# A change to a kernel

A Trainium2 kernel in raw Bass. Each change is traced through the code before it is run; then its result is given, and at the end why.

## The inputs

The reference program's inputs, by name, type and shape:

~~~text
x: float32 [64, 32, 256]
ctx_1024: float32 [64, 257, 256]
L0_xattn_Wq: float32 [256, 256]
L0_xattn_bq: float32 [256]
L0_xattn_Aq: float32 [8, 256]
L0_xattn_Bq: float32 [256, 8]
L0_xattn_Wk: float32 [256, 256]
L0_xattn_bk: float32 [256]
L0_xattn_Ak: float32 [8, 256]
L0_xattn_Bk: float32 [256, 8]
L0_xattn_Wv: float32 [256, 256]
L0_xattn_bv: float32 [256]
L0_xattn_Av: float32 [8, 256]
L0_xattn_Bv: float32 [256, 8]
L0_xattn_Wo: float32 [256, 256]
L0_xattn_bo: float32 [256]
L0_xattn_Ao: float32 [8, 256]
L0_xattn_Bo: float32 [256, 8]
L0_attn_ln1_g: float32 [256]
L0_attn_ln1_b: float32 [256]
L0_attn_ln2_g: float32 [256]
L0_attn_ln2_b: float32 [256]
L0_attn_tm_mu_k: float32 [256]
L0_attn_tm_mu_v: float32 [256]
L0_attn_tm_mu_r: float32 [256]
L0_attn_time_decay: float32 [256]
L0_attn_time_first: float32 [256]
L0_attn_Wk: float32 [256, 256]
L0_attn_Wv: float32 [256, 256]
L0_attn_Wr: float32 [256, 256]
L0_attn_Wo: float32 [256, 256]
L0_attn_router_w: float32 [256, 8]
L0_attn_cm_mu_k: float32 [8, 256]
L0_attn_cm_mu_r: float32 [8, 256]
L0_attn_eWk: float32 [8, 256, 512]
L0_attn_eWv: float32 [8, 512, 256]
L0_attn_eWr: float32 [8, 256, 256]
L0_ffn_w1s: float32 [256, 1024]
L0_ffn_w2s: float32 [256, 1024]
L0_ffn_w3s: float32 [1024, 256]
L0_ffn_W1: float32 [8, 256, 1024]
L0_ffn_W2: float32 [8, 256, 1024]
L0_ffn_W3: float32 [8, 1024, 256]
L0_ffn_Wg: float32 [256, 8]
~~~

## The kernel

This version passes the check below. Parts that the changes do not touch are left out, as marked.

~~~python
from contextlib import ExitStack
import concourse.bass as bass
from concourse import mybir
P = 128
F32 = mybir.dt.float32
BF16 = mybir.dt.bfloat16
I32 = mybir.dt.int32
U32 = mybir.dt.uint32
ALU = mybir.AluOpType
ACT = mybir.ActivationFunctionType
AX = mybir.AxisListType.X
EPS = 1e-5
# ... lines 13 to 16 left out
def need(eng, sem, value):
    if not isinstance(value, int) or value > 0:
        eng.wait_ge(sem, value)
EARLY = 2 + 2 + 2 * 256
LATE = 2 * 8 + 6 + 12 + 32 + 2 * 256
def perceiver_block(nc, x_in, ctx_n, ctx_t, w_att, lora, early_in, late_in, w_mix,
                    w_moe, w1s, w2s, w3s, W1, W2, W3, Wg, out):
    BATCH, S, D = x_in.shape
    KD = D // P
    G = BATCH * S // P
    BG = P // S
    TC = 2
    TL = TC * P + 1
    KW = TL + S
    R = lora.shape[0]
    E = Wg.shape[1]
# ... lines 33 to 36 left out
    TOK = BATCH * S
    SP1 = S + 1
# ... lines 39 to 42 left out
    with cx, nc.allow_non_contiguous_dma(reason="per-channel vectors, one element a partition"):
        def sb(name, shape, dt=F32, where=cx):
            return where.enter_context(nc.sbuf_tensor(name, shape, dt))
# ... lines 46 to 57 left out
        a_x2 = sb("a_x2", [P, G, D])
        xz = sb("xz", [P, G, D])
        iota_e = sb("iota_e", [P, E])
        tile_lo = sb("tile_lo", [P, G])
        NT1 = (2 * TOK - E) // P + E
        iota_t = sb("iota_t", [P, NT1])
        ws12 = a_x2[:].rearrange("p c d -> p (c d)").rearrange("p (i k h) -> p i k h", i=2, k=KD)
        r2_w = sb("r2_w", [P, KD, E])
        before_m = sb("before_m", [P, P], BF16)
        ones_m = sb("ones_m", [P, P], BF16)
        ones_e = sb("ones_e", [P, E])
        logits2, hot2 = sb("logits2", [P, G, E]), sb("hot2", [P, G, E])
        top2, at2 = sb("top2", [P, 2, 8]), sb("at2", [P, G, 8], U32)
        mask2 = sb("mask2", [P, G, E], BF16)
# ... lines 72 to 81 stand in the diff
        gate = sb("gate", [P, 2, G])
        t_w = sb("t_w", [P, 4, KD, D])
        ws3 = t_w[:].rearrange("p i k d -> p (i k d)").rearrange("p (f d) -> p f d", d=D)
        late = sb("late", [P, LATE])
        r_w = late[:, 0:16].rearrange("p (k e) -> p k e", e=E)
        mu = late[:, 16:22].rearrange("p (i k) -> p i k", k=KD)
        g1, b1, wd, u_c, g2_c, b2_c = (late[:, 22 + 2 * i:24 + 2 * i] for i in range(6))
        cm_mu = late[:, 34:34 + 2 * E * KD].rearrange("p (i e k) -> p i e k", i=2, k=KD)
        g2, b2 = (late[:, 66 + D * i:66 + D * (i + 1)] for i in range(2))
        wexp = sb("wexp", [P, KD])
        wneg = sb("wneg", [P, KD])
        e_room = sb("e_room", [P, KD])
        e_top = sb("e_top", [P, 1])
        r_low = sb("r_low", [P, 1])
        zero_rows = sb("zero_rows", [BATCH, D])
# ... lines 97 to 103 left out
        CAP_T = TOK // P
        T_ROWS = (E * CAP_T + E) * P
        logits = sb("logits", [P, G, E])
        top = sb("top", [P, G, 8])
        top_at = sb("top_at", [P, 2, 8], U32)
        hot = sb("hot", [P, G, 2, E])
        listed = sb("listed", [P, G, 2], U32)
# ... lines 111 to 116 left out
        token = sb("token", [P, G, 2], I32)
        zero_tab = sb("zero_tab", [P, T_ROWS // P * 2], I32)
# ... lines 119 to 124 left out
        expert1, place1 = sb("expert1", [P, NT1], I32), sb("place1", [P, NT1], I32)
        pick = sb("pick", [P, NT1, 2], I32)
# ... lines 127 to 129 left out
        FLOATS_B = 10768
        arena_a = sb("arena_a", [P, FLOATS_A], F32, moe_scope)
        arena_b = sb("arena_b", [P, FLOATS_B], F32, moe_scope)
        class Carve:
            def __init__(self, arena, size, at=0):
                self.arena, self.size, self.at = arena, size, at
            def take(self, *shape):
                n = 1
                for d in shape:
                    n *= d
                lo, self.at = self.at, self.at + n
                assert self.at <= self.size, (self.at, self.size)
                flat = self.arena[:, lo:self.at]
                if len(shape) == 1:
                    return flat
                names = " ".join("abcd"[:len(shape)])
                return flat.rearrange(f"p ({names}) -> p {names}", **{"abcd"[i]: d for i, d in enumerate(shape)})
        N3 = 3
        in_a = Carve(arena_a, FLOATS_A)
        kT = [in_a.take(BG, KD, KW) for _ in range(N3)]
        ctx_sb = in_a.take(N3, BG * TC * D + D)
        KEY_F, VAL_F = BG * KD * KW, BG * TC * D + D
        assert in_a.at == N3 * (KEY_F + VAL_F) and N3 * KEY_F + VAL_F >= E * KD * FK
        early = in_a.take(EARLY)
        bq_c, bk_c = early[:, 0:KD], early[:, KD:2 * KD]
        bv_b, bo_b = early[:, 4:4 + D], early[:, 4 + D:4 + 2 * D]
        hn, v_own, o_nat = (in_a.take(2, D) for _ in range(3))
        hnT, qT, oT = (in_a.take(2, KD, P) for _ in range(3))
        prob = in_a.take(2, KW)
        probT = in_a.take(2, 3, P)
        w_T = in_a.take(4, KD, D)
        lora_sb = Carve(arena_b, FLOATS_B).take(8, D)[0:R]
        EI = 4
        in_b = Carve(arena_b, FLOATS_B)
        z_in = in_b.take(2, D)
        xn = [in_b.take(KD, BG, SP1) for _ in range(2)]
        pp, dk, e1b, e2b, e_in, evb, num, den, rw = (in_b.take(2, D) for _ in range(9))
        aa = in_b.take(2, D)
        z3, ei = in_b.take(2, D), in_b.take(EI, D)
        zT3 = in_b.take(2, KD, P)
        bb, er = in_b.take(D), in_b.take(2, D)
        rise, xm = in_b.take(KD, P), in_b.take(2, 3, KD, P)
        NM = 3
        in_a = Carve(arena_a, FLOATS_A)
        ewk_sb = in_a.take(E, KD * FK)
        ewv_sb = in_a.take(E, FKC * D)
        ewr_sb = xz[:].rearrange("p c d -> p (c d)").rearrange("p (e k) -> p e k", e=E)
        pair, y = in_a.take(NM, 2 * D), in_a.take(NM, D)
        wk_e = in_a.take(2, KD * FK)
        in_b = Carve(arena_b, FLOATS_B)
        prevT, diffT, xk, xr = (in_b.take(2, KD * P) for _ in range(4))
        assert in_b.at <= 4 * D + 2 * KD * BG * SP1 + 2 * D
        h_relu = sb("h_relu", [P, 2, FK], F32, moe_scope)
        hT = sb("hT", [P, 2, FK], F32, moe_scope)
        sig = sb("sig", [P, 2, D], F32, moe_scope)
        scratch = sb("scratch", [P, NT1 * E], F32, moe_scope)
        cmp_eg = scratch[:, 0:E * G].rearrange("p (e g) -> p e g", g=G)
        cmp_te = scratch[:].rearrange("p (t e) -> p t e", e=E)
        hot_moved = scratch[:, 0:2 * G * E].rearrange("p (g e) -> p g e", e=E)
        rows_e = nc.dram_tensor("rows_e", [BATCH * SP1, D], F32)
# ... lines 190 to 196 stand in the diff
            return (sem1(n) for n in names.split())
        ld_w, ld_e, ld_lora, ld_y = sems1("ld_w ld_e ld_lora ld_y")
        X_PARTS = ((0, 1), (1, 4), (4, 8), (8, 12), (12, 16))
        ld_x = [sem1(f"ld_x{i}") for i in range(len(X_PARTS))]
        ld_kt = [sem1(f"ld_kt{i}") for i in range(N3)]
        ld_ctx = [sem1(f"ld_ctx{i}") for i in range(N3)]
        po_id, dv_set, pe_lora, wneg_done, po_mix = sems1("po_id dv_set pe_lora wneg_done po_mix")
        pe_h, pe_q, pe_v, pe_s, pe_pt, pe_o, pe_ot, pe_w = sems1("pe_h pe_q pe_v pe_s pe_pt pe_o pe_ot pe_w")
        dv_st0, dv_xm, dv_v, dv_max, dv_o, dv_x1, dv_st1 = sems1("dv_st0 dv_xm dv_v dv_max dv_o dv_x1 dv_st1")
        ac_hn, ac_a, ac_h, ac_q, ac_exp, ac_pt, ac_ot = sems1("ac_hn ac_a ac_h ac_q ac_exp ac_pt ac_ot")
        po_r0, po_v1, po_r1, po_m1, po_r2, po_xb = sems1("po_r0 po_v1 po_r1 po_m1 po_r2 po_xb")
        ld_moe_r, ld_moe_k, ld_moe_v = sems1("ld_moe_r ld_moe_k ld_moe_v")
        ei_out = [sem1(f"ei_out{i}") for i in range(EI)]
        zero_out, zero_tab_out = sems1("zero_out zero_tab_out")
        pe_z, pe_k, pe_vv, pe_r, pe_x, pe_e, pe_l, pe_rank, pe_tot = sems1(
            "pe_z pe_k pe_vv pe_r pe_x pe_e pe_l pe_rank pe_tot")
        ac_zin, ac_xn, ac_eb, ac_e, ac_er, ac_z3, ac_zT, ac_lg = sems1(
            "ac_zin ac_xn ac_eb ac_e ac_er ac_z3 ac_zT ac_lg")
        dv_dk, dv_aa, dv_ev, dv_den2, dv_rw, dv_x2, dv_mv, dv_mask, dv_prod, dv_slot, dv_map = sems1(
            "dv_dk dv_aa dv_ev dv_den2 dv_rw dv_x2 dv_mv dv_mask dv_prod dv_slot dv_map")
        po_set, po_num, po_r3, po_ei, po_sum, po_tab = sems1(
            "po_set po_num po_r3 po_ei po_sum po_tab")
        m_pa, m_pr, m_ph, m_py, m_ap, m_asig, m_arelu, m_awk = sems1("m_pa m_pr m_ph m_py m_ap m_asig m_arelu m_awk")
        m_dd, m_dx, m_dsq, m_dy, m_mu, m_gap = sems1("m_dd m_dx m_dsq m_dy m_mu m_gap")
        m_got = [sem1(f"m_got{i}") for i in range(NM)]
        m_put = [sem1(f"m_put{i}") for i in range(NM)]
        m_x12, dv_map_a, dv_cnt_a, pe_tot_a, po_tab_a = sems1("m_x12 dv_map_a dv_cnt_a pe_tot_a po_tab_a")
        m_row, m_gate, m_token = sems1("m_row m_gate m_token")
# ... lines 225 to 232 left out
        TA = 9
        PICKED = ((0, 1), (1, 2), (2, 3), (3, 6), (6, TA), (TA, TA + 1), (TA + 1, TA + 2), (TA + 2, TA + 6), (TA + 6, TA + 15), (TA + 15, NT1))
        m_pick = [sem1(f"m_pick{i}") for i in range(len(PICKED))]
# ... lines 236 to 238 left out
        def of_seq(t):
            return t.rearrange("p (j s) -> p j s", s=S)
# ... lines 241 to 244 left out
        def picked_by(n):
            for i, (lo, hi) in enumerate(PICKED):
                if lo <= n < hi:
                    return m_pick[i], 16 * (hi - lo)
# ... lines 249 to 251 left out
        def moe_pick(sp, tiles):
            for n in tiles:
# ... lines 254 to 258 left out
                at = sp.value_load(place1[0:1, n:n + 1], min_val=0, max_val=T_ROWS // P - 1)
                sp.dma_start(pick[:, n], tab_e[bass.ds(at * P, P), :]).then_inc(picked_by(n)[0], 16)
        def moe_pool(pool):
            def gather(n):
# ... lines 263 to 265 left out
                        pool.wait_ge(ei_out[i], OUT_PER * len(range(i, G if n else CUT, EI)))
                if n == 0:
                    pool.wait_ge(zero_out, 16)
                    pool.wait_ge(dv_x1, G)
                e = pool.value_load(expert1[0:1, n:n + 1], min_val=0, max_val=E - 1)
                need(pool, m_dx, n - NM + 1)
                pool.wait_ge(*picked_by(n))
                nc.gpsimd.tensor_copy(mu_e[:, n % NM], cm_mu[:, :, e]).then_inc(m_mu, 1)
                rows = (CUT if n < TA else G) * BG * SP1 - 1
                for i in range(2):
                    nc.gpsimd.indirect_dma_start(out=pair[:, n % NM, i * D:(i + 1) * D], out_offset=None,
                                                 in_=rows_e.ap()[0:rows + 1, :],
                                                 in_offset=bass.IndirectOffsetOnAxis(ap=pick[:, n, i:i + 1], axis=0)
                                                 ).then_inc(m_got[n % NM], 16)
# ... lines 280 to 286 stand in the diff
                    gather(n)
                c = m - TA
                if 0 <= c < G:
                    if c == 0:
                        pool.wait_ge(dv_x2, G)
                        pool.wait_ge(ac_z3, G)
                    nc.gpsimd.tensor_tensor(x1[:, c], x1[:, c], a_x2[:, c], ALU.add).then_inc(m_x12, 1)
                if m == NT1 - NM:
                    second_constants()
            return gather, step
        def moe_tensor(pe):
            def turned(n):
                pe.wait_ge(m_got[n % NM], n // NM * 32 + 32)
                if n == 0:
# ... lines 301 to 317 left out
            def receptance(n):
                mapped(pe, n)
                e = pe.value_load(expert1[0:1, n:n + 1], min_val=0, max_val=E - 1)
# ... lines 321 to 329 left out
            def down(n):
                e = pe.value_load(expert1[0:1, n:n + 1], min_val=0, max_val=E - 1)
# ... lines 332 to 350 left out
        def moe_scalar(act):
            def copies(n):
# ... lines 353 to 361 left out
                e = act.value_load(expert1[0:1, n:n + 1], min_val=0, max_val=E - 1)
# ... lines 363 to 389 left out
        def moe_vector(dve):
            def row_numbers():
# ... lines 392 to 414 left out
                at = listed[:].rearrange("p g k -> p (g k)")
                nc.vector.tensor_tensor(lim_k[:], lim_k[:], at, ALU.is_gt)
# ... lines 417 to 456 left out
        def mix_sync(sp):
# ... lines 458 to 464 left out
            def store_normed(n):
                sp.wait_ge(po_ei, 2 * n + 2)
                for j in range(BG):
                    sp.dma_start(seqs_e[n * BG + j, 1:SP1], ei[j * S:(j + 1) * S, n % EI]).then_inc(ei_out[n % EI], 16)
            load_x(0)
            sp.dma_start(w_T.rearrange("p i k o -> p (i k o)"), w_att).then_inc(ld_w, 16)
            load_keys(0)
            load_x(1)
            load_keys(1)
            sp.dma_start(late[:], late_in).then_inc(ld_y, 16)
            sp.dma_start(t_w[:].rearrange("p i k o -> p (i k o)"), w_mix).then_inc(ld_y, 16)
            load_keys(2)
            load_x(2)
            for s in range(STEPS):
                n, g = s + N3, live(s - LAG - 4)
                if n in (5, 8):
                    load_x(3 if n == 5 else 4)
                if n < G:
                    load_keys(n)
                if s == 2:
# ... lines 485 to 492 stand in the diff
                    moe_pick(sp, range(TA))
            sp.dma_start(r2_w[:], Wg.rearrange("(k p) e -> p k e", p=P)).then_inc(ld_s, 16)
            moe_pick(sp, range(TA, NT1))
            sp.wait_ge(m_x12, G)
            for i, w in enumerate((w1s, w2s)):
                sp.dma_start(ws12[:, i], w.rearrange("(k p) h -> p k h", p=P)).then_inc(ld_s, 16)
            sp.dma_start(ws3, w3s.rearrange("(f p) d -> p f d", p=P)).then_inc(ld_s, 16)
        def mix_pool(pool):
            nc.gpsimd.memset(ident[:], 0.0)
            nc.gpsimd.memset(eps_pow[:], -0.5)
            pool.drain()
            nc.gpsimd.affine_select(out=ident[:], in_=ident[:], compare_op=ALU.not_equal, fill=1.0,
                                    base=0, pattern=[[-1, P]], channel_multiplier=1).then_inc(po_id, 1)
            pool.wait_ge(ld_e, 16)
            def time_mix_constants():
                pool.wait_ge(ld_y, 16 * 2)
                nc.gpsimd.memset(zero_rows[:], 0.0)
                nc.gpsimd.memset(zero_tab[:], 0)
# ... lines 511 to 520 left out
                nc.gpsimd.memset(w_tab[:].rearrange("p k (j s) -> p (k j) s", s=S)[:, :, S - 1:S], NEG).then_inc(po_mix, 1)
            def routing_constants():
# ... lines 523 to 527 left out
                nc.gpsimd.affine_select(out=before_m[:], in_=before_m[:], compare_op=ALU.is_gt, fill=0.0, base=0,
                                        pattern=[[1, P]], channel_multiplier=-1)
                nc.gpsimd.iota(iota_e[:], [[1, E]], base=0, channel_multiplier=0, allow_small_or_imprecise_dtypes=True)
                nc.gpsimd.iota(tile_lo[:], [[P, G]], base=0, channel_multiplier=0, allow_small_or_imprecise_dtypes=True)
                nc.gpsimd.iota(tile_hi[:], [[P, G]], base=P, channel_multiplier=0, allow_small_or_imprecise_dtypes=True)
                nc.gpsimd.memset(taken_a[:], 0.0)
                nc.gpsimd.iota(iota_t[:], [[1, NT1]], base=0, channel_multiplier=0, allow_small_or_imprecise_dtypes=True)
                for j in range(BG):
                    pool.drain()
                    nc.gpsimd.iota(token[j * S:(j + 1) * S], [[BG * SP1, G], [1, 2]], base=j * SP1, channel_multiplier=1)
# ... lines 538 to 541 left out
                nc.gpsimd.memset(dk.rearrange("p r (q s) -> p (r q) s", s=S)[:, :, 0:1], -NEG)
# ... lines 543 to 580 left out
                pool.wait_ge(dv_ev, n + 1)
                nc.gpsimd.tensor_tensor(num[:, n % 2], num[:, n % 2], aa[:, n % 2], ALU.add).then_inc(po_num, 1)
            def normed(n):
                pool.wait_ge(ac_z3, n + 1)
                need(pool, ei_out[n % EI], n // EI * OUT_PER)
                nc.gpsimd.tensor_tensor(ei[:, n % EI], z3[:, n % 2], g2, ALU.mult).then_inc(po_ei, 1)
                pool.wait_ge(po_ei, 2 * n + 1)
                nc.gpsimd.tensor_tensor(ei[:, n % EI], ei[:, n % EI], b2, ALU.add).then_inc(po_ei, 1)
            def count(n):
                pool.wait_ge(dv_mask, n + 1)
                need(pool, pe_rank, n)
                need(pool, po_sum, n)
                if n > CUT:
                    pool.wait_ge(pe_tot_a, 1)
# ... lines 595 to 601 stand in the diff
                                                 out_offset=bass.IndirectOffsetOnAxis(ap=listed[:, n, k:k + 1], axis=0),
                                                 in_=token[:, n], in_offset=None).then_inc(po_tab_a if n < CUT else po_tab, 16)
            gather, moe = moe_pool(pool)
            rstd0(0)
            for s in range(STEPS):
                a, c = live(s), live(s - 2)
                w, x, g, h, i = (live(s - LAG - k) for k in (2, 3, 4, 5, 6))
                if live(s + 1) is not None:
                    rstd0(s + 1)
                if w is not None:
                    numerator(w)
                if i is not None:
                    list_tokens(i)
                if g is not None:
# ... lines 616 to 637 left out
        def mix_tensor(pe):
# ... lines 639 to 701 left out
            def scores(n):
# ... lines 703 to 706 left out
                for k in range(KD):
                    for j in range(BG):
                        last = nc.tensor.matmul(bS[j * S:(j + 1) * S, 0:KW], qT[:, n % 2, k, j * S:(j + 1) * S],
                                                kT[n % N3][:, j, k], start=k == 0, stop=k == KD - 1)
                last.then_inc(pe_s, 1)
            def prob_T(n):
# ... lines 713 to 717 left out
                for j in range(BG):
                    last = nc.tensor.matmul(bPL[j * S:(j + 1) * S, TC * P + j * S:TC * P + (j + 1) * S],
                                            prob[:, n % 2, TL:KW], ident[:, j * S:(j + 1) * S], start=True, stop=True)
# ... lines 721 to 752 left out
            def attended(n):
# ... lines 754 to 759 left out
                for c in range(TC):
                    for j in range(BG):
                        last = nc.tensor.matmul(bXO[j * S:(j + 1) * S, 0:D], probT[:, n % 2, c, j * S:(j + 1) * S],
# ... lines 763 to 1005 left out
        def mix_vector(dve):
# ... lines 1007 to 1038 left out
            def change(n):
# ... lines 1040 to 1042 left out
                now, prev = (xn[n % 2][:, :, :, o:o + S].rearrange("p k j s -> p (k j) s") for o in (1, 0))
                nc.vector.tensor_tensor(of_seq(rise.rearrange("p k t -> p (k t)")), now, prev, ALU.subtract)
            def mixed(n):
                need(dve, pe_r, n - 1)
                for i in range(3):
                    for k in range(KD):
                        last = nc.vector.scalar_tensor_tensor(of_seq(xm[:, n % 2, i, k]), of_seq(rise[:, k]), mu[:, i, k:k + 1],
                                                              xn[n % 2][:, k, :, 0:S], ALU.mult, ALU.add)
# ... lines 1051 to 1055 left out
            def key_rise(n):
                need(dve, ac_e, n - 1)
                nc.vector.tensor_tensor(of_seq(dk[:, n % 2])[:, :, 1:S], of_seq(bK[:, 0:D])[:, :, 1:S],
                                        of_seq(pp[:, n % 2])[:, :, 0:S - 1], ALU.subtract).then_inc(dv_dk, 1)
# ... lines 1060 to 1097 left out
            def one_hot(n):
                nc.vector.tensor_tensor(hot[:, n], iota_e[:].unsqueeze(1).to_broadcast([P, 2, E]),
                                        top_at[:, n % 2, 0:2].unsqueeze(2).to_broadcast([P, 2, E]), ALU.is_equal)
# ... lines 1101 to 1259 left out
        GROUPS = [(0, 1), (1, 2)] + [(c, c + 2) for c in range(2, G, 2)]
        NGR = len(GROUPS)
        NT2 = (TOK - E) // P + E
        SLOTS = ([("s", c) for c in range(NGR + 2)] + [("r", n) for n in range(NT2)]
                 + [("s", c) for c in range(NGR + 2, G)])
        NSLOT = len(SLOTS)
        assert NSLOT == G + NT2
        UNIT_R = [SLOTS.index(("r", n)) for n in range(NT2)]
        UNIT_S = [SLOTS.index(("s", c)) for c in range(G)]
        HH = HC // 2
        NF, NZ = 2, NM
        rows_z = nc.dram_tensor("rows_z", [TOK, D], F32).ap()
        rows_f = nc.dram_tensor("rows_f", [NT2 * P, D], F32).ap()
        in_a = Carve(arena_a, FLOATS_A)
        we12 = in_a.take(NF, 2 * KD * H).rearrange("p w (i k h) -> p w i k h", i=2, k=KD)
        we3 = in_a.take(NF, HC, D)
        ya, yb = (in_a.take(G, D) for _ in range(2))
        in_b = Carve(arena_b, FLOATS_B)
        zT_c = in_b.take(G, KD, P)
        hT_f = in_b.take(2, HC, P)
# ... lines 1280 to 1295 stand in the diff
                count[i % parts] += 16 * n
                yield sems[i % parts], count[i % parts]
        after_moe = [NT1 // NM * 32] * NM
        got_all = list(counted_on(m_got, NM, after_moe, [2 * (hi - lo) for lo, hi in GROUPS] + [1] * NT2))
# ... lines 1300 to 1306 stand in the diff
        def in_slot(i, kind):
            return SLOTS[i][1] if 0 <= i < NSLOT and SLOTS[i][0] == kind else None
        def part2_sync(sp):
            for c in range(G):
                sp.wait_ge(c_dv_z, c + 1)
                sp.dma_start(rows_z[c * P:(c + 1) * P, :], z4[:, c]).then_inc(c_put, 16)
            def load_w12(n):
                e = sp.value_load(expert2[0:1, n:n + 1], min_val=0, max_val=E - 1)
                if n >= NF:
                    sp.wait_ge(g_pe_g, UNIT_R[n - NF] * 2 + 2)
                for i, w in enumerate((W1, W2)):
                    sp.dma_start(we12[:, n % NF, i], w[e].rearrange("(k p) h -> p k h", p=P)).then_inc(got_w12[n][0], 16)
            def load_w3(n):
                e = sp.value_load(expert2[0:1, n:n + 1], min_val=0, max_val=E - 1)
# ... lines 1321 to 1337 stand in the diff
            for c in range(G - 1):
                sp.wait_ge(f_sum, c + 1)
                sp.dma_start(out_nat[c], xz[:, c]).then_inc(f_out, 16)
            sp.wait_ge(g_dv_y, NSLOT)
            sp.dma_start(out_nat[G - 1], xz[:, G - 1]).then_inc(f_out, 16)
            sp.wait_ge(f_out, 16 * G)
        def part2_pool(pool):
            for i in range(NM):
                pool.wait_ge(m_put[i], NT1 // NM * 16)
            pool.wait_ge(m_row, 1)
            def gather_sums(g, i=None, half=None):
                for c in range(*GROUPS[g]):
                    if half not in (None, c % 2):
                        continue
                    if half is not None:
                        pool.wait_ge(g_pe_u, i * 2 + 1 + half)
                    for k, t in enumerate((ya, yb)):
                        nc.gpsimd.indirect_dma_start(out=t[:, c], out_offset=None, in_=rows_y[:, :],
                                                     in_offset=bass.IndirectOffsetOnAxis(ap=slot1[:, k, c:c + 1], axis=0)
                                                     ).then_inc(got_sum[g][0], 16)
            def rstd(g):
                lo, hi = GROUPS[g]
# ... lines 1360 to 1377 stand in the diff
            gather_sums(0)
            gather_sums(1)
            rstd(0)
            for i in range(NGR):
                if i + 2 < NGR:
                    gather_sums(i + 2, i, 0)
                if i + 1 < NGR:
# ... lines 1385 to 1394 stand in the diff
                pool.wait_ge(*put_tile[n])
            for (lo, hi), (landed, _) in zip(Y_PARTS, got_y):
                for c in range(lo, hi):
                    if c % 2 == 0:
                        half = UNIT_R[NT2 - 1] * 2 + 4 + c // 2
                        pool.wait_ge(*((g_pe_g, half + 1) if half < 2 * NSLOT - 2 else (g_pe_u, half)))
                    nc.gpsimd.indirect_dma_start(out=yg[:, c], out_offset=None, in_=rows_f[:, :],
                                                 in_offset=bass.IndirectOffsetOnAxis(ap=slot2[:, c:c + 1], axis=0)
                                                 ).then_inc(landed, 16)
        def part2_tensor(pe):
            def transposed(g):
                lo, hi = GROUPS[g]
                pe.wait_ge(c_dv_z, hi)
                need(pe, c_ac_z, g)
                for c in range(lo, hi):
                    for k in range(KD):
                        last = nc.tensor.transpose(bZ[:, ((c - lo) * KD + k) * P:((c - lo) * KD + k + 1) * P],
                                                   z4[:, c, k * P:(k + 1) * P], ident[:])
                last.then_inc(c_pe_z, 1)
            def router(g):
                lo, hi = GROUPS[g]
                pe.wait_ge(c_ac_z, g + 1)
                need(pe, c_dv_prod, g)
                for c in range(lo, hi):
                    for k in range(KD):
                        last = nc.tensor.matmul(bL[:, (c - lo) * E:(c - lo + 1) * E], zT_c[:, c, k], r2_w[:, k],
                                                start=k == 0, stop=k == KD - 1)
                last.then_inc(c_pe_l, 1)
            def ranks(g):
                lo, hi = GROUPS[g]
                pe.wait_ge(c_dv_mask, g + 1)
                for c in range(lo, hi):
                    o = bL[:, (2 + c - lo) * E:(3 + c - lo) * E]
                    nc.tensor.matmul(o, before_m[:], mask2[:, c], start=True, stop=False)
                    if c > lo:
                        nc.tensor.matmul(o, ones_m[:], mask2[:, lo], start=False, stop=False)
                    last = nc.tensor.matmul(o, ones_m[:], earlier2[:, g], start=False, stop=True)
# ... lines 1432 to 1437 stand in the diff
                for k in range(KD):
                    last = nc.tensor.transpose(bZ[:, k * P:(k + 1) * P], zr[:, n % NZ, k * P:(k + 1) * P], ident[:])
                last.then_inc(c_pe_z, 1)
            def hidden(u, half):
                n = in_slot(u, "r")
                if n is None:
                    zT, w12 = zT_c[:, in_slot(u, "s")], ws12
                else:
                    zT, w12 = zT_f[:, n % NF], we12[:, n % NF]
                    if half == 0:
                        pe.wait_ge(c_ac_z, NGR + n + 1)
                        pe.wait_ge(*got_w12[n])
                for i, (bank, done, free) in enumerate(((bU, g_pe_u, g_ac_g), (bG, g_pe_g, g_dv_h))):
                    need(pe, free, u * 2 + half - 1)
# ... lines 1452 to 1457 left out
                    last.then_inc(done, 1)
            def down(u):
                n = in_slot(u, "r")
                if n is not None:
                    pe.wait_ge(*got_w3[n])
                w3 = ws3 if n is None else we3[:, n % NF]
                pe.wait_ge(g_dv_h, u * 2 + 2)
                need(pe, g_dv_y, u - 1)
                for f in range(HC):
                    last = nc.tensor.matmul(bY[u % 2][:, 0:D], hT_f[:, u % 2, f], w3[:, f], start=f == 0, stop=f == HC - 1)
                last.then_inc(g_pe_y, 1)
            transposed(0)
            pe.wait_ge(ld_s, 16 * 4)
# ... lines 1471 to 1476 stand in the diff
                if i + 1 < NGR:
                    transposed(i + 1)
                if in_slot(i + 1, "r") is not None:
                    transpose_z(in_slot(i + 1, "r"))
                if i > 0:
                    down(i - 1)
                if i + 1 < NGR:
                    router(i + 1)
            down(NSLOT - 1)
        def part2_scalar(act):
            nc.scalar.preload_act_table(ACT.Gelu)
            def copy_z(g):
                lo, hi = GROUPS[g]
                act.wait_ge(c_pe_z, g + 1)
                nc.scalar.activation(zT_c[:, lo:hi].rearrange("p c k t -> p (c k t)"), bZ[:, 0:(hi - lo) * KD * P],
                                     ACT.Copy).then_inc(c_ac_z, 1)
            def router(g):
                lo, hi = GROUPS[g]
                act.wait_ge(c_pe_l, g + 1)
                nc.scalar.activation(logits2[:, lo:hi].rearrange("p c e -> p (c e)"), bL[:, 0:(hi - lo) * E],
                                     ACT.Copy).then_inc(c_ac_lg, 1)
            def copy_tile(n):
                act.wait_ge(c_pe_z, NGR + n + 1)
                if n >= NF:
                    act.wait_ge(g_pe_g, UNIT_R[n - NF] * 2 + 2)
                nc.scalar.activation(zT_f[:, n % NF].rearrange("p k t -> p (k t)"), bZ[:, 0:KD * P],
                                     ACT.Copy).then_inc(c_ac_z, 1)
# ... lines 1504 to 1514 left out
            for i in range(NSLOT):
# ... lines 1516 to 1518 left out
                if i + 1 < NGR:
# ... lines 1520 to 1522 left out
                if i + 1 < NGR:
                    router(i + 1)
        def part2_vector(dve):
            dve.wait_ge(m_x12, G)
            dve.wait_ge(m_gate, 1)
            def combine(g):
                chunks = range(*GROUPS[g])
                lo, hi = GROUPS[g]
# ... lines 1531 to 1543 left out
                nc.vector.tensor_scalar(var4[:, lo:hi], mv4[:, lo:hi, 1], EPS, None, ALU.add).then_inc(c_dv_var, 1)
            def normed(g):
                dve.wait_ge(c_po_r, g + 1)
                for c in range(*GROUPS[g]):
                    nc.vector.tensor_scalar(z4[:, c], xz[:, c], mv4[:, c, 0:1], rs4[:, c:c + 1],
                                            ALU.subtract, ALU.mult).then_inc(c_dv_z, 1)
            def largest(g):
                lo, hi = GROUPS[g]
# ... lines 1552 to 1558 left out
                nc.vector.tensor_tensor(hot2[:, lo:hi], iota_e[:].unsqueeze(1).to_broadcast([P, hi - lo, E]),
                                        at2[:, lo:hi, 0:1].to_broadcast([P, hi - lo, E]), ALU.is_equal)
                dve.drain()
                if g == 0:
                    dve.wait_ge(m_token, 1)
                nc.vector.tensor_copy(mask2[:, lo:hi], hot2[:, lo:hi])
                nc.vector.tensor_tensor(earlier2[:, g + 1], earlier2[:, g], hot2[:, lo], ALU.add)
                dve.drain()
                last = nc.vector.tensor_tensor(earlier2[:, g + 1], earlier2[:, g + 1],
                                               hot2[:, hi - 1] if hi - lo > 1 else no_hot[:], ALU.add)
                last.then_inc(c_dv_mask, 1)
            def places(g):
                lo, hi = GROUPS[g]
                dve.wait_ge(c_pe_rank, g + 1)
                last = nc.vector.tensor_tensor(hot_r2[:, 0:hi - lo], hot2[:, lo:hi],
                                               bL[:, 2 * E:(2 + hi - lo) * E].rearrange("p (c e) -> p c e", e=E), ALU.mult)
                last.then_inc(c_dv_prod, 1)
                dve.drain()
# ... lines 1577 to 1583 stand in the diff
                dve.drain()
                nc.vector.reduce_sum(n_tiles[:], cmp_eg, AX)
                dve.drain()
                nc.vector.tensor_tensor_scan(t_end[:], ones_e[:], n_tiles[:], 0.0, ALU.mult, ALU.add)
                dve.drain()
                nc.vector.tensor_tensor(cmp_te[:, 0:NT2], t_end[:].unsqueeze(1).to_broadcast([P, NT2, E]),
                                        iota_t[:, 0:NT2].unsqueeze(2).to_broadcast([P, NT2, E]), ALU.is_le)
                nc.vector.tensor_tensor(moved[:], t_end[:], n_tiles[:], ALU.subtract)
                dve.drain()
                nc.vector.reduce_sum(te_f[:, 0:NT2], cmp_te[:, 0:NT2], AX)
                dve.drain()
                nc.vector.tensor_scalar(expert2[:], te_f[:, 0:NT2], float(E - 1), None, ALU.min)
                nc.vector.tensor_tensor(cmp_te[:, 0:NT2], cmp_te[:, 0:NT2],
                                        n_tiles[:].unsqueeze(1).to_broadcast([P, NT2, E]), ALU.mult)
                nc.vector.scalar_tensor_tensor(te_f[:, 0:NT2], te_f[:, 0:NT2], float(CAP_T), iota_t[:, 0:NT2],
                                               ALU.mult, ALU.add)
                dve.drain()
                nc.vector.reduce_sum(tb_f[:, 0:NT2], cmp_te[:, 0:NT2], AX)
                dve.drain()
                nc.vector.tensor_tensor(place2[:], te_f[:, 0:NT2], tb_f[:, 0:NT2], ALU.subtract).then_inc(c_dv_map, 1)
            def row_numbers():
# ... lines 1605 to 1611 left out
                nc.vector.scalar_tensor_tensor(slot2[:], moved_k[:, 0:G], float(P), listed2[:],
                                               ALU.mult, ALU.add).then_inc(c_dv_row, 1)
            def products(u, half):
                dve.wait_ge(g_ac_g, u * 2 + half + 1)
                dve.wait_ge(g_pe_g, u * 2 + half + 1)
                if half == 0:
                    need(dve, g_pe_y, u - 1)
                nc.vector.tensor_tensor(hT_f[:, u % 2, half * HH:(half + 1) * HH].rearrange("p f t -> p (f t)"),
                                        bG[half][:], act_g[:, half], ALU.mult).then_inc(g_dv_h, 1)
            def take(u):
                c, n = in_slot(u, "s"), in_slot(u, "r")
                dve.wait_ge(g_pe_y, u + 1)
                if n is not None:
                    if n >= NF:
                        dve.wait_ge(*put_tile[n - NF])
                    nc.vector.tensor_copy(yr[:, n % NF], bY[u % 2][:, 0:D]).then_inc(g_dv_y, 1)
                else:
                    nc.vector.tensor_tensor(xz[:, c], bY[u % 2][:, 0:D], xz[:, c], ALU.add).then_inc(g_dv_y, 1)
            def finish(part):
                dve.drain()
                dve.wait_ge(*got_y[part])
                for c in range(*Y_PARTS[part]):
                    nc.vector.tensor_tensor(xz[:, c], xz[:, c], yg[:, c], ALU.add).then_inc(f_sum, 1)
            combine(0)
            normed(0)
            for i in range(NSLOT):
                if i >= 2:
                    take(i - 2)
                if i + 1 < NGR:
                    combine(i + 1)
                if i < NGR:
                    largest(i)
                products(i, 0)
                if i == NSLOT - 1:
                    finish(1)
                if i < NGR:
                    places(i)
                if i + 1 < NGR:
# ... lines 1650 to 1655 stand in the diff
                if i == NSLOT - 2:
                    finish(0)
            take(NSLOT - 2)
            finish(2)
            dve.drain()
            take(NSLOT - 1)
        with nc.Block() as block:
            @block.sync
            def _(sp):
                mix_sync(sp)
                part2_sync(sp)
            @block.gpsimd
            def _(pool):
                mix_pool(pool)
# ... lines 1670 to 1682 left out
def laid_out(inputs):
# ... lines 1684 to 1690 left out
    G = x.shape[0] * x.shape[1] // P
# ... lines 1692 to 1700 left out
    main, last = by_chunk[:, :, :T], by_chunk[:, :, T]
    main = main.reshape(G, BG, P, T // P, D)
    nat = main.transpose(0, 2, 1, 3, 4).reshape(G, P, -1)
    last_rows = np.repeat(last, P // BG, axis=1)
    order = main.transpose(0, 1, 3, 2, 4).reshape(G, BG, T, D)
    order = np.concatenate([order, last[:, :, None]], axis=2)
    ctx_t = order.reshape(G, BG, T + 1, D // P, P).transpose(0, 4, 1, 3, 2)
    arrays = {
        "x": x,
        "ctx_n": np.concatenate([nat, last_rows], axis=2),
        "ctx_t": ctx_t.reshape(G, P, -1),
        "w_att": np.stack([in_k(att["W" + n].T) for n in "qkvo"], axis=1).reshape(P, -1),
        "lora": np.concatenate([att["A" + n] for n in "qkvo"] + [att["B" + n].T for n in "qkvo"], axis=1),
        "early": np.concatenate([col(att["bq"]), col(att["bk"]), row(att["bv"]), row(att["bo"])], axis=1),
        "late": np.concatenate([in_k(tm["router_w"]).reshape(P, -1)] + [col(tm["tm_mu_" + n]) for n in "kvr"]
                               + [col(tm[n]) for n in ("ln1_g", "ln1_b", "time_decay", "time_first", "ln2_g", "ln2_b")]
                               + [tm["cm_mu_" + n].reshape(-1, P).T for n in "kr"]
                               + [row(tm["ln2_g"]), row(tm["ln2_b"])], axis=1),
        "w_mix": np.stack([in_k(tm["W" + n]) for n in "kvro"], axis=1).reshape(P, -1),
# ... lines 1720 to 1724 left out
    arrays["w_moe"] = np.concatenate(packed, axis=1)
# ... lines 1726 to 1728 left out
def kernel(**inputs):
# ... lines 1730 to 1734 left out
    for name, a in laid_out(inputs).items():
        arrays[f"in_{name}_dram"] = a
        args.append(nc.dram_tensor(f"in_{name}_dram", a.shape, _mybir.dt.from_np(a.dtype), kind="ExternalInput").ap())
    shape = inputs['x'].shape
    args.append(nc.dram_tensor("out_0_dram", shape, _mybir.dt.float32, kind="ExternalOutput").ap())
# ... lines 1740 to 1742 left out
~~~

## The check

Each version is built for the chip and then run in the instruction-level simulator with its race detector on. The run must end, and the outputs must be finite and agree with the reference within bounds. A version can fail by a data race, a semaphore race, a deadlock, NaN or inf, wrong values, a read of memory that it has not written, or a refusal by the build. The simulator fills memory that was never written with NaN and refuses most reads of bytes that still belong to an earlier tile.

## Change 1, to the kernel above

~~~diff
--- before.py
+++ after.py
@@ -72,10 +72,13 @@
         earlier2 = sb("earlier2", [P, G // 2 + 2, E], BF16)
         no_hot, hot_r2, rank2 = sb("no_hot", [P, E]), sb("hot_r2", [P, 2, E]), sb("rank2", [P, 2])
         listed2, slot2 = sb("listed2", [P, G], U32), sb("slot2", [P, G], U32)
-        token2 = sb("token2", [P, G], I32)
+        NL = E * (BATCH * S // P) + E
+        iota_l, token2 = sb("iota_l", [P, NL]), sb("token2", [P, G])
+        list_i, q_i, r_i = sb("list_i", [P, NL], U32), sb("q_i", [P, 2], U32), sb("r_i", [P, 2], U32)
+        q_f, r_f = sb("q_f", [P, 2]), sb("r_f", [P, 2])
         NT2_ = (BATCH * S - E) // P + E
         expert2, place2 = sb("expert2", [P, NT2_], I32), sb("place2", [P, NT2_], I32)
-        pick2 = sb("pick2", [P, NT2_, 1], I32)
+        pick2 = sb("pick2", [P, NT2_, 1], U32)
         st4, mv4 = sb("st4", [P, 2, 6]), sb("mv4", [P, G, 2])
         var4, rs4 = sb("var4", [P, G]), sb("rs4", [P, G])
         slot1 = sb("slot1", [P, 2, G], U32)
@@ -190,7 +193,6 @@
         seqs_e = rows_e.ap().rearrange("(b s) d -> b s d", s=SP1)
         rows_y = nc.dram_tensor("rows_y", [NT1 * P, D], F32).ap()
         tab_e = nc.dram_tensor("tab_e", [T_ROWS, 2], I32).ap()
-        tab_f = nc.dram_tensor("tab_f", [T_ROWS, 1], I32).ap()
         def sem1(name):
             return sem(name)
         def sems1(names):
@@ -280,7 +282,9 @@
             def second_constants():
                 nc.gpsimd.memset(earlier2[:, 0], 0.0)
                 nc.gpsimd.memset(no_hot[:], 0.0)
-                nc.gpsimd.iota(token2[:], [[P, G]], base=0, channel_multiplier=1).then_inc(m_token, 1)
+                nc.gpsimd.iota(iota_l[:], [[1, NL]], base=0, channel_multiplier=0, allow_small_or_imprecise_dtypes=True)
+                nc.gpsimd.iota(token2[:], [[P, G]], base=0, channel_multiplier=1,
+                               allow_small_or_imprecise_dtypes=True).then_inc(m_token, 1)
             def step(m):
                 n = m + NM
                 if n < NT1:
@@ -485,8 +489,6 @@
                     sp.wait_ge(po_mix, 1)
                     sp.dma_start(seqs_e[:, 0], zero_rows[:]).then_inc(zero_out, 16)
                     sp.dma_start(tab_e.rearrange("(p f) o -> p (f o)", p=P), zero_tab[:]).then_inc(zero_tab_out, 16)
-                    sp.dma_start(tab_f.rearrange("(p f) o -> p (f o)", p=P),
-                                 zero_tab[:, 0:T_ROWS // P]).then_inc(zero_tab_out, 16)
                 if g is not None:
                     store_normed(g)
                 if s == MOE_AT - 2:
@@ -595,7 +597,7 @@
                 nc.gpsimd.tensor_tensor(earlier[:, (n + 1) % 2], earlier[:, n % 2], mask[:, n % 2], ALU.add).then_inc(po_sum, 1)
             def list_tokens(n):
                 if n == 0:
-                    pool.wait_ge(zero_tab_out, 32)
+                    pool.wait_ge(zero_tab_out, 16)
                 pool.wait_ge(dv_slot, n + 1)
                 for k in range(2):
                     nc.gpsimd.indirect_dma_start(out=tab_e[:, :],
@@ -1280,16 +1282,16 @@
         act_g = in_b.take(2, HH * P)
         zr, z4, yg = in_b.take(NZ, D), ya, x1
         zT_f, yr = in_b.take(NF, KD, P), in_b.take(NF, D)
+        at_row, at_list = in_b.take(2, P), in_b.take(2, NL)
         bZ, bU, bG, bY, bL = banks[0], banks[1:3], banks[3:5], banks[5:7], banks[7]
         g_pe_u, g_pe_g, g_pe_y, g_ac_g, g_dv_h, g_dv_y = sems1("g_pe_u g_pe_g g_pe_y g_ac_g g_dv_h g_dv_y")
         c_put = sem1("c_put")
         c_pe_z, c_pe_l, c_pe_rank, c_ac_z, c_ac_lg = sems1("c_pe_z c_pe_l c_pe_rank c_ac_z c_ac_lg")
-        c_dv_var, c_dv_z, c_dv_mask, c_dv_prod, c_dv_slot, c_dv_map, c_dv_row = sems1(
-            "c_dv_var c_dv_z c_dv_mask c_dv_prod c_dv_slot c_dv_map c_dv_row")
-        c_po_r, c_po_tab = sems1("c_po_r c_po_tab")
+        c_dv_var, c_dv_z, c_dv_mask, c_dv_prod, c_dv_at, c_dv_map, c_dv_row = sems1(
+            "c_dv_var c_dv_z c_dv_mask c_dv_prod c_dv_at c_dv_map c_dv_row")
+        c_po_r, c_po_pick, c_pe_list, c_dv_list = sems1("c_po_r c_po_pick c_pe_list c_dv_list")
         f_sum, f_out = sems1("f_sum f_out")
         Y_PARTS = ((0, 8), (8, 12), (12, G))
-        AHEAD = 3
         def counted_on(sems, parts, first, sizes):
             count = list(first)
             for i, n in enumerate(sizes):
@@ -1300,7 +1302,6 @@
         got_sum, got_tile = got_all[:NGR], got_all[NGR:]
         after_tiles = [max(v for s, v in got_all if s is m) for m in m_got]
         got_y = list(counted_on(m_got, NM, after_tiles, [hi - lo for lo, hi in Y_PARTS]))
-        got_pick = list(counted_on(m_pick, 2 * AHEAD, [16 * (hi - lo) for lo, hi in PICKED[:2 * AHEAD]], [1] * NT2))
         got_w12 = list(counted_on(ld_kt, NF, [len(range(i, G, N3)) * 16 for i in range(NF)], [2] * NT2))
         got_w3 = list(counted_on(ld_ctx, NF, [len(range(i, G, N3)) * 16 for i in range(NF)], [1] * NT2))
         put_tile = list(counted_on(m_put, NF, [NT1 // NM * 16] * NF, [1] * NT2))
@@ -1321,17 +1322,9 @@
                 if n >= NF:
                     sp.wait_ge(g_pe_y, UNIT_R[n - NF] + 1)
                 sp.dma_start(we3[:, n % NF], W3[e].rearrange("(f p) d -> p f d", p=P)).then_inc(got_w3[n][0], 16)
-            def pick_rows(n):
-                at = sp.value_load(place2[0:1, n:n + 1], min_val=0, max_val=T_ROWS // P - 1)
-                sp.dma_start(pick2[:, n], tab_f[bass.ds(at * P, P), :]).then_inc(got_pick[n][0], 16)
             sp.wait_ge(c_dv_map, 1)
-            sp.wait_ge(c_po_tab, 16 * G)
-            for n in range(AHEAD):
-                pick_rows(n)
             for n in range(NT2):
                 load_w12(n)
-                if n + AHEAD < NT2:
-                    pick_rows(n + AHEAD)
                 if n > 0:
                     load_w3(n - 1)
             load_w3(NT2 - 1)
@@ -1360,18 +1353,11 @@
                 pool.wait_ge(c_dv_var, g + 1)
                 nc.gpsimd.tensor_tensor(rs4[:, lo:hi], var4[:, lo:hi], eps_pow[:].to_broadcast([P, hi - lo]),
                                         ALU.pow).then_inc(c_po_r, 1)
-            def list_rows(g):
-                pool.wait_ge(*((g_pe_y, g) if g else (g_pe_g, 2)))
-                if g == 0:
-                    pool.wait_ge(zero_tab_out, 32)
-                    pool.wait_ge(m_token, 1)
-                pool.wait_ge(c_dv_slot, g + 1)
-                for c in range(*GROUPS[g]):
-                    nc.gpsimd.indirect_dma_start(out=tab_f[:, :],
-                                                 out_offset=bass.IndirectOffsetOnAxis(ap=listed2[:, c:c + 1], axis=0),
-                                                 in_=token2[:, c:c + 1], in_offset=None).then_inc(c_po_tab, 16)
             def gather_tile(n):
+                at = pool.value_load(place2[0:1, n:n + 1], min_val=0, max_val=NL - 1)
                 need(pool, c_pe_z, NGR + n - NZ + 1 if n >= NZ else 0)
+                nc.gpsimd.tensor_copy(pick2[:, n], list_i[:, bass.ds(at, 1)]).then_inc(c_po_pick, 1)
+                pool.wait_ge(c_po_pick, n + 1)
                 nc.gpsimd.indirect_dma_start(out=zr[:, n % NZ], out_offset=None, in_=rows_z[:, :],
                                              in_offset=bass.IndirectOffsetOnAxis(ap=pick2[:, n, 0:1], axis=0)
                                              ).then_inc(got_tile[n][0], 16)
@@ -1385,10 +1371,9 @@
                     rstd(i + 1)
                 if i + 2 < NGR:
                     gather_sums(i + 2, i, 1)
-                list_rows(i)
             pool.wait_ge(c_put, G * 16)
+            pool.wait_ge(c_dv_list, 1)
             for n in range(NT2):
-                pool.wait_ge(*got_pick[n])
                 gather_tile(n)
             pool.wait_ge(c_dv_row, 1)
             for n in range(NT2 - NF, NT2):
@@ -1432,6 +1417,13 @@
                 if g == NGR - 1:
                     last = nc.tensor.matmul(bL[:, 4 * E:5 * E], ones_m[:], earlier2[:, NGR], start=True, stop=True)
                 last.then_inc(c_pe_rank, 1)
+            def listed_rows(g):
+                lo, hi = GROUPS[g]
+                pe.wait_ge(c_dv_at, g + 1)
+                for c in range(lo, hi):
+                    last = nc.tensor.matmul(bL[:, 8 * E:8 * E + NL], at_row[:, c % 2], at_list[:, c % 2],
+                                            start=c == 0, stop=c == G - 1)
+                last.then_inc(c_pe_list, 1)
             def transpose_z(n):
                 pe.wait_ge(c_ac_z, NGR + n)
                 pe.wait_ge(*got_tile[n])
@@ -1471,6 +1463,8 @@
             router(0)
             for i in range(NSLOT):
                 hidden(i, 0)
+                if 0 < i <= NGR:
+                    listed_rows(i - 1)
                 if i < NGR:
                     ranks(i)
                 hidden(i, 1)
@@ -1577,7 +1571,25 @@
                 nc.vector.reduce_sum(rank2[:, 0:hi - lo], hot_r2[:, 0:hi - lo], AX)
                 dve.drain()
                 nc.vector.scalar_tensor_tensor(listed2[:, lo:hi], at2[:, lo:hi, 0], float(TOK), rank2[:, 0:hi - lo],
-                                               ALU.mult, ALU.add).then_inc(c_dv_slot, 1)
+                                               ALU.mult, ALU.add)
+            def list_factors(g):
+                lo, hi = GROUPS[g]
+                n = hi - lo
+                nc.vector.tensor_scalar(q_i[:, 0:n], listed2[:, lo:hi], 7, None, ALU.logical_shift_right)
+                nc.vector.tensor_scalar(r_i[:, 0:n], listed2[:, lo:hi], P - 1, None, ALU.bitwise_and)
+                dve.drain()
+                nc.vector.tensor_copy(q_f[:, 0:n], q_i[:, 0:n])
+                nc.vector.tensor_copy(r_f[:, 0:n], r_i[:, 0:n])
+                dve.drain()
+                need(dve, c_pe_list, g)
+                for c in range(lo, hi):
+                    nc.vector.tensor_scalar(at_row[:, c % 2], iota_l[:, 0:P], r_f[:, c - lo:c - lo + 1], None, ALU.is_equal)
+                    last = nc.vector.tensor_scalar(at_list[:, c % 2], iota_l[:], q_f[:, c - lo:c - lo + 1],
+                                                   token2[:, c:c + 1], ALU.is_equal, ALU.mult)
+                last.then_inc(c_dv_at, 1)
+            def take_list():
+                dve.wait_ge(c_pe_list, NGR)
+                nc.vector.tensor_copy(list_i[:], bL[:, 8 * E:8 * E + NL]).then_inc(c_dv_list, 1)
             def tile_map():
                 nc.vector.tensor_tensor(cmp_eg, bL[:, 4 * E:5 * E].unsqueeze(2).to_broadcast([P, E, G]),
                                         tile_lo[:].unsqueeze(1).to_broadcast([P, E, G]), ALU.is_gt)
@@ -1650,6 +1662,10 @@
                     normed(i + 1)
                 if i == NGR - 1:
                     tile_map()
+                if i < NGR:
+                    list_factors(i)
+                if i == NGR:
+                    take_list()
                 products(i, 1)
                 if i == NGR:
                     row_numbers()
~~~

### Trace

1. The diff in order. (a) Allocations: `token2` becomes F32; `iota_l`, `list_i`, `q_i`, `r_i`, `q_f`, `r_f` are new; `pick2` becomes U32. (b) `tab_f` goes. (c) `second_constants` adds an iota and makes `token2` float. (d) The zeroing DMA of `tab_f` goes. (e) `zero_tab_out` is awaited at 16. (f) `at_row`, `at_list` are carved from `arena_b`; semaphores `c_dv_at`, `c_po_pick`, `c_pe_list`, `c_dv_list` replace `c_dv_slot`, `c_po_tab`; `AHEAD` and `got_pick` go. (g) Sync loses `pick_rows`. (h) Pool loses `list_rows`; `gather_tile` reads `place2` and copies from `list_i`. (i) PE gains `listed_rows` into `bL[:, 8E:8E+NL]`, after `hidden(i, 0)`. (j) Vector's `places` loses its final increment; `list_factors` and `take_list` are added.

2. Shapes. D=256, KD=2, E=8 follow from `LATE`; the unrolled constants fit G=16. NL = 8*16+8 = 136. `bL[:, 64:200]` fits 512 columns. The GROUPS are (0,1), (1,2), then seven pairs, so NGR=9. With HC=8 (a 512-column `bG[half]` is four chunks of 128), the printed second-part carve of `arena_b` is 4096+2048+1024+768+512+512+256+272 = 9488 of 10768. It fits, subject to unprinted takes. The new SBUF tensors are about 0.5 KiB each or less; the full total cannot be formed.

3. Zeroing count. Is 16 enough on `zero_tab_out`? Only the `tab_e` DMA remains, and it increments by 16. The other waiter, in `list_rows`, is removed. This closes.

4. Constants. `iota_l` is issued before the `token2` iota that carries `m_token`. Vector awaits `m_token` in `largest(0)`, before `list_factors(0)`. Could the increment cover only the second iota across the Q7 cores? Each core works in order on its own 16 partitions, and the Trainium skill's GPSIMD page says completion needs all eight cores; every core has therefore passed the earlier one. It closes.

5. Pool gather. `c_dv_list` is awaited before the first tile, and it follows `take_list`. `list_i` is `[P, NL]`; index `at` is at most 135. `pick2[:, n]` is `[P, 1]`. The copy increments `c_po_pick` to n+1 and Pool waits n+1 before the indirect DMA, so the offsets have landed. `expert2` and `place2` come with `c_dv_map`; `tile_map` runs at i=8 before `list_factors(8)`, and `c_dv_list` comes at i=9 on the same engine, after drains and a PE round trip. The vector's `place2` write precedes `list_factors(8)`, which contains drains. Closed.

6. Does `list_factors` read a finished `listed2`? `places(i)` ends with `nc.vector.scalar_tensor_tensor(listed2[:, lo:hi], ...)`, now without an increment and with no drain behind it. At i=0 the printed order is `places(0)`, `normed(1)`, then `list_factors(0)`, whose first instruction is `tensor_scalar(q_i[:, 0:n], listed2[:, lo:hi], 7, ...)`.

7. What stands between them at i=0: `dve.wait_ge(c_po_r, 2)` and the `z4` operation of group 1. `c_po_r` = 2 comes from Pool's `rstd(1)`, which waits on `c_dv_var`, 2, incremented by `combine(1)`. That sits before `places(0)` on Vector, so the wait covers nothing of the `listed2` write. `normed` has no drain. The middle trips i=1..7 are the same, with two `z4` operations. At i=8 `normed` is absent but `tile_map` has drains, so that trip is ordered. The drain in `list_factors` comes only after both reads.

8. The Trainium skill's VectorE page says the pipeline flush does not make a same-engine read-after-write safe and that a semaphore is needed; it measured that one intervening op removes staleness, so the values may be right on the chip. Yet no semaphore or explicit drain orders the pair, whereas the surrounding code puts `dve.drain()` in each such dependency. This is an unordered write and read of the same bytes, first met at i=0.

9. PSUM bank 7. ACT's `router(1)` reads `bL[:, 0:E]` after `c_pe_l` = 2, issued by PE at the end of trip 0. On trip 1 PE runs `hidden(1, 0)`, then `listed_rows(0)`, which writes bank 7. Does a wait cover the ACT read? `hidden(1, 0)` needs `g_ac_g` ≥ 1 and `g_dv_h` ≥ 1, both from unit 0 half 0. `listed_rows(0)` waits `c_dv_at` ≥ 1, from Vector trip 0; only `largest(1)`, on Vector trip 1, would need ACT's logits, and that gates `ranks(1)`, which is issued later. Nothing orders the ACT read with this write.

10. The columns differ (0..7 against 64..199), but the Trainium skill's PSUM page puts a collision at bank × quadrant, reads and writes alike. The previous code met this with `ranks` behind `c_dv_mask` and `router` behind `c_dv_prod`. So a second unordered pair exists, at trips 1 to 8.

11. Accumulation. `listed_rows` uses `start=c == 0, stop=c == G - 1` over 16 matmuls spread across trips 1 to 9. Do the bits survive? On trip 1, `listed_rows(0)` sets bits in columns 64..199; then `ranks(1)` issues `start=True` in the same bank and all quadrants, clearing them, and `router(2)` does so again. On trip 2, c=1 with `start=False` overwrites. The pattern repeats: on trip 9, c=14 overwrites and c=15 adds. `take_list` then holds only tokens of chunks 14 and 15; other entries are 0, so most tiles gather row 0 of `rows_z`. On the chip the values would be finite and wrong.

12. Buffer reuse. `at_row[:, c % 2]` and `at_list` are rewritten after `need(dve, c_pe_list, g)`, so PE has finished the previous group. PE reads them after `c_dv_at`, whose last increment follows in-order Vector writes. `take_list` waits `c_pe_list` 9, and PE has no later bank 7 writes. No deadlock appears: PE trip 1 needs Vector trip 0 only, and Vector trip 9 needs PE trip 9's `listed_rows(8)`, issued before `hidden(9, 1)`.

13. Ranking. The unsynchronised `listed2` pair exists on every schedule at i=0, and the bank 7 pair follows on trip 1. The lost accumulation is certain too. The forecast is a data race first, with the lost accumulation as the alternative if the detector overlooks both pairs.

Verdict before the run: it fails with a data race (chance of passing: 3 in 100).

### Result

The version failed with a data race.

~~~text
RaceCondition: Single-core race (core 0)
READ(listed2) without proper synchronization with prior op WRITE(listed2) which is DVE instruction #935, but this READ is only synchronized with DVE instructions through #934.
Prior Instruction I-15652 : DVE TensorScalarPtr out=[dt.uint32@listed2_set:[[16, 128], [1, 1]]] in=[dt.uint32@at2_set:[[128, 128], [8, 1]], 2048, dt.float32@rank2_set:[[2, 128], [1, 1]]] op0=AluOpType.mult reverse0=False op1=AluOpType.add reverse1=False apply_transpose=False is_tensor_scalar_addr=False is_scalar_tensor_tensor=True is_tensor_tensor_scan=False negate_second_output=False 
Current Instruction I-15655 : DVE TensorScalarPtr out=[dt.uint32@q_i_set:[[2, 128], [1, 1]]] in=[dt.uint32@listed2_set:[[16, 128], [1, 1]], 7] op0=AluOpType.logical_shift_right reverse0=False op1=AluOpType.bypass reverse1=False apply_transpose=False is_tensor_scalar_addr=False is_scalar_tensor_tensor=False is_tensor_tensor_scan=False negate_second_output=False 
~~~

## Trying a fix

Steps 6 to 8 found it: I-15655's READ is synchronized only through DVE #934, while I-15652's `listed2` WRITE is #935. A drain opening `list_factors` supplies the order. Steps 9 to 11 also hold, so bank 7 gets ordering waits and each group's sum goes to `list_i`.

~~~diff
--- before.py
+++ after.py
@@ -1373,5 +1373,5 @@
                     gather_sums(i + 2, i, 1)
             pool.wait_ge(c_put, G * 16)
-            pool.wait_ge(c_dv_list, 1)
+            pool.wait_ge(c_dv_list, NGR)
             for n in range(NT2):
                 gather_tile(n)
@@ -1409,4 +1409,5 @@
                 lo, hi = GROUPS[g]
                 pe.wait_ge(c_dv_mask, g + 1)
+                need(pe, c_dv_list, g)
                 for c in range(lo, hi):
                     o = bL[:, (2 + c - lo) * E:(3 + c - lo) * E]
@@ -1421,7 +1422,8 @@
                 lo, hi = GROUPS[g]
                 pe.wait_ge(c_dv_at, g + 1)
+                pe.wait_ge(c_ac_lg, min(g + 2, NGR))
                 for c in range(lo, hi):
                     last = nc.tensor.matmul(bL[:, 8 * E:8 * E + NL], at_row[:, c % 2], at_list[:, c % 2],
-                                            start=c == 0, stop=c == G - 1)
+                                            start=c == lo, stop=c == hi - 1)
                 last.then_inc(c_pe_list, 1)
             def transpose_z(n):
@@ -1574,4 +1576,5 @@
                                                ALU.mult, ALU.add)
             def list_factors(g):
+                dve.drain()
                 lo, hi = GROUPS[g]
                 n = hi - lo
@@ -1588,7 +1591,12 @@
                                                    token2[:, c:c + 1], ALU.is_equal, ALU.mult)
                 last.then_inc(c_dv_at, 1)
-            def take_list():
-                dve.wait_ge(c_pe_list, NGR)
-                nc.vector.tensor_copy(list_i[:], bL[:, 8 * E:8 * E + NL]).then_inc(c_dv_list, 1)
+            def take_list(g):
+                dve.wait_ge(c_pe_list, g + 1)
+                part = bL[:, 8 * E:8 * E + NL]
+                if g == 0:
+                    last = nc.vector.tensor_copy(list_i[:], part)
+                else:
+                    last = nc.vector.tensor_tensor(list_i[:], list_i[:], part, ALU.add)
+                last.then_inc(c_dv_list, 1)
             def tile_map():
                 nc.vector.tensor_tensor(cmp_eg, bL[:, 4 * E:5 * E].unsqueeze(2).to_broadcast([P, E, G]),
@@ -1654,4 +1662,6 @@
                 if i < NGR:
                     largest(i)
+                if 0 < i <= NGR:
+                    take_list(i - 1)
                 products(i, 0)
                 if i == NSLOT - 1:
@@ -1665,6 +1675,4 @@
                 if i < NGR:
                     list_factors(i)
-                if i == NGR:
-                    take_list()
                 products(i, 1)
                 if i == NGR:
~~~

The drain orders `listed2`. `c_ac_lg` holds `listed_rows` behind ACT's read, and `c_dv_list` holds `ranks` behind Vector's. Each group starts and stops its own sum, so later starts cannot erase it; `list_i` collects nine integer sums, and Pool waits for 9. The new waits look only back to issued work, so no cycle appears. No memory is added. Left-out ACT lines and the mixed U32 and F32 addition remain the risk, a modest one. Chance of passing: 82 in 100.

The patched version passed the check.

The run passed, so all hunks together satisfy the check; a chip run was not made. The patch cures the `listed2` pair by the drain. The hunks for bank 7 and the accumulation were not tested alone. It gives up the single sum over all groups in PSUM, and `ranks` now waits for Vector's `take_list` of the previous group. `need(dve, c_pe_list, g)` in `list_factors` becomes redundant. No further place to mend shows.

## Why change 1 failed

The deciding rule comes from the message, and the VectorE page agrees: the flush after each operation does not make a same-engine read-after-write safe. The page also measured that one intervening Vector operation removes the staleness, and one stands here, so harm from this pair on a chip is unsettled (not run). Before the change the printed reader at this point was Pool's `list_rows`, protected by `c_dv_slot`.

The trace in hindsight. The forecast was right. Steps 6 to 8 decided it: they named the write, the read, the missing drain and the wait that does not cover the write.

Step 12 is false in "PE trip 1 needs Vector trip 0 only": `ranks(1)` on that trip waits for `c_dv_mask` at 2, from `largest(1)` on Vector trip 1. Its conclusion of no deadlock was not tested on the failing version, since that run stopped at the race; the patched version ran to the end with other waits.

The result settles that the detector sees the `listed2` pair. The lost accumulation of step 11 follows from the printed code. The bank 7 pair of steps 9 and 10 rests in part on the order of ACT lines that are left out. No run showed either. The patched version has neither: `listed_rows` waits for `c_ac_lg`, starts at `c == lo`, and the groups are summed in `list_i`. Step 2 rested on `HC`, whose line is left out; the takes that it adds up are printed.

To carry over. When a consumer moves onto its producer's own Vector queue and the old semaphore goes, look for a drain or completion wait between the write and the first read. When matmuls accumulate across loop trips, check each other `start=True` in that bank on the same quadrants.
